# A change to a kernel

A Trainium2 kernel in Tile. Each change is traced through the code before it is run; then its result is given, and at the end why.

## The kernel

This version passes the check below. Parts that the changes do not touch are left out, as marked.

~~~python
from contextlib import ExitStack
import numpy as np
import concourse.bacc as bacc
import concourse.bass as bass
import concourse.tile as tile
from concourse import mybir
from concourse.bass_utils import run_bass_kernel_spmd
from concourse.masks import make_identity
F32 = mybir.dt.float32
F16 = mybir.dt.float16
BF16 = mybir.dt.bfloat16
I32 = mybir.dt.int32
F8 = mybir.dt.float8e4
AF = mybir.ActivationFunctionType
OP = mybir.AluOpType
AX = mybir.AxisListType
PSUM = bass.MemoryType.PSUM
DRAM = bass.MemoryType.DRAM
EPS = 1e-5
D = 64
R = 64
H = 128
DE = 32
BK = 125
CT = 28
UT = 14
RW = 643
GQ = 5
SB = 4
XS = 4096.0
BIG = 1 << 20
class Dims:
    def __init__(self, N, E):
        self.N, self.E = N, E
        self.NB = N // BK
        self.T = -(-E // 128)
        self.EP = self.T * 128
        self.NCH = -(-self.T // CT)
        self.TP = self.NCH * CT
        self.NR = -(-E // RW)
        self.KLR = max(self.EP, self.NR * RW) + 256
        self.GPB = BK // GQ
        self.NG = self.NB * self.GPB
        assert N % BK == 0 and self.NB % 4 == 0
    def tiles(self, c):
        return min(CT, self.T - c * CT)
FIRST = (
# ... lines 48 to 51 left out
WEIGHTS = (
# ... lines 53 to 71 left out
def pack(inp, spec):
    cols = []
    for _, w, rows in spec:
        c = np.zeros((128, w), np.float32)
        for r, v in rows(inp).items():
            c[r : r + v.shape[0]] = v
        cols.append(c)
    return np.concatenate(cols, axis=1)
def host_layout(inp, N, E):
    d = Dims(N, E)
    def pad(a, n, v):
        out = np.full((n,) + a.shape[1:], v, a.dtype)
        out[: a.shape[0]] = a
        return out
    def chunked(a, v):
        a = pad(a, d.EP, v)
        cols = []
        for c in range(d.NCH):
            n = d.tiles(c)
            s = c * CT * 128
            cols.append(a[s : s + n * 128].reshape(128, n))
        return pad(np.concatenate(cols, axis=1).T, d.TP, v).T
    src, dst = inp["src"], inp["dst"]
    ety = inp["edge_type_64"]
    w = inp["edge_weight1"].reshape(-1)
    attr = pad(inp["edge_attr_32"], d.EP, 0)
    dstp = pad(dst, d.EP, BIG)
    djp = np.full((d.NCH, CT * 128), BIG, dst.dtype)
    ajp = np.zeros((d.NCH, DE, CT * 128), attr.dtype)
    for c in range(d.NCH):
        n = d.tiles(c)
        s = c * CT * 128
# ... lines 104 to 131 left out
    )
    return {k: np.ascontiguousarray(v) for k, v in a.items()}
class Gnn:
    def __init__(self, tc, N, E, ap, out, ctx, stop=None):
        self.tc, self.nc, self.d, self.ap, self.out = tc, tc.nc, Dims(N, E), ap, out
        self.ctx = ctx
        self.cp = ctx.enter_context(tc.tile_pool(name="cp", bufs=1))
        self.dr = ctx.enter_context(tc.tile_pool(name="dr", bufs=1, space=DRAM))
    def setup(self):
        nc, d, cp, dr, ap = self.nc, self.d, self.cp, self.dr, self.ap
        def const(name, shape, dt=F32):
            return cp.tile(shape, dt, name=name)
        self.ident = const("ident", [128, 128])
        make_identity(nc, self.ident)
        self.II = const("II", [128, D])
        nc.vector.tensor_add(self.II, self.ident[:, 0:D], self.ident[:, D:128])
        self.II2 = const("II2", [128, 2 * D])
        nc.vector.tensor_copy(self.II2[:, 0:D], self.II)
        nc.vector.tensor_copy(self.II2[:, D : 2 * D], self.II)
        self.iota = const("iota", [128, 128])
        nc.gpsimd.iota(
            self.iota, pattern=[[1, 128]], base=0, channel_multiplier=0,
            allow_small_or_imprecise_dtypes=True,
        )
        self.iota16 = const("iota16", [128, 512], F16)
        nc.gpsimd.iota(
            self.iota16, pattern=[[1, 512]], base=0, channel_multiplier=0,
            allow_small_or_imprecise_dtypes=True,
        )
        self.iotap = const("iotap", [128, 1])
        nc.gpsimd.iota(
            self.iotap, pattern=[[1, 1]], base=0, channel_multiplier=1,
            allow_small_or_imprecise_dtypes=True,
        )
        self.ones = const("ones", [128, 128])
        nc.vector.memset(self.ones, 1.0)
        self.ident8 = const("ident8", [128, 128], F8)
        nc.vector.tensor_copy(self.ident8, self.ident, saturate=False)
        self.m15 = const("m15", [128, 1])
        nc.vector.memset(self.m15, -15.0)
        def unpack(name, spec, eng):
            t = const(name, [128, sum(w for _, w, _ in spec)])
            eng.dma_start(t, ap[name])
            o = 0
            for n, w, _ in spec:
                setattr(self, n, t[:, o : o + w])
                o += w
        unpack("first", FIRST, nc.sync)
        unpack("weights", WEIGHTS, nc.scalar)
        self.compT, self.rw2 = self.compT[:D], self.rw2[:D]
        self.bias, self.mW2T, self.mb2, self.uW1b = (
            t[:D] for t in (self.bias, self.mW2T, self.mb2, self.uW1b)
        )
        self.Wc, self.uW1a = self.Wc[:DE], self.uW1a[: D + 1]
        self.Wm = const("Wm", [H, H])
        self.Wab = const("Wab", [D, 2 * H])
        nc.gpsimd.tensor_copy(self.Wab[:, 0:H], self.Wa[:D])
        nc.gpsimd.tensor_copy(self.Wab[:, H : 2 * H], self.Wb[:D])
        base_bi = const("base_bi", [128, d.NCH], I32)
        nc.scalar.dma_start(base_bi, ap["base"])
        self.base_bi, self.base_i = base_bi, base_bi[0:1, :]
        self.bp = const("bp", [128, d.NCH])
        nc.vector.tensor_scalar(self.bp, base_bi, self.iotap[:, 0:1], None, op0=OP.add)
        self.dl = const("dl", [128, d.TP])
        self.badcol = const("badcol", [128, 20])
        nc.vector.memset(self.badcol, 0.0)
        self.bad = const("bad", [1, 1], I32)
        self.deg = const("deg", [BK, d.NB])
        self.dinv = const("dinv", [BK, d.NB])
        self.din2 = const("din2", [BK, d.NB])
        self.dout2 = const("dout2", [BK, d.NB])
        self.cflag = const("cflag", [128, d.NB, GQ])
        self.rp5 = const("rp5", [1, d.NG], I32)
        self.zt = dr.tile([d.N * R, D], F32, name="zt")
        self.KL = dr.tile([d.KLR, 2], F32, name="KL")
        self.rpd = dr.tile([1, d.N + 128], F32, name="rpd")
        self.rp5d = dr.tile([1, d.NG], I32, name="rp5d")
        self.degd = dr.tile([1, d.N], F32, name="degd")
        self.Cd = [
            dr.tile([BK, SB, d.NB * BK], F8, name=f"Cd{b}") for b in range(d.NB // SB)
        ]
        self.dinvd = dr.tile([1, d.N], F32, name="dinvd")
        self.Pd = dr.tile([d.N, H], F32, name="Pd")
        self.Qd = dr.tile([d.N + 128, H], F32, name="Qd")
        self.x2Td = dr.tile([D, d.N], F32, name="x2Td")
        self.x2d = dr.tile([BK, d.NB * D], F32, name="x2d")
    def prep(self, pp, pool, rowp):
        nc, d, ap = self.nc, self.d, self.ap
        NB = d.NB
        rfi = pool.tile([BK, d.NR], I32, name="rfi")
        nc.scalar.dma_start(rfi, ap["rf"][0:1, :].to_broadcast([BK, d.NR]))
        rff = pool.tile([BK, d.NR], F32, name="rff")
        nc.vector.tensor_copy(rff, rfi)
        nval = pool.tile([BK, NB], F32, name="nval")
# ... lines 226 to 229 left out
        m = pool.tile([BK, NB], F32, name="m")
        scr = pool.tile([BK, max(RW, d.NR)], BF16, name="scr")
        for b in range(NB):
            nc.vector.tensor_scalar(
                scr[:, : d.NR], rff, nval[:, b : b + 1], None, op0=OP.is_lt, op1=OP.add,
                accum_out=m[:, b : b + 1],
            )
            if b % 4 == 3:
                yield
        ridx = pool.tile([BK, NB], I32, name="ridx")
        nc.vector.tensor_scalar(ridx, m, 1.0, 0.0, op0=OP.subtract, op1=OP.max)
        cnt = pool.tile([BK, NB], F32, name="cnt")
        for b in range(NB):
            rif = rowp.tile([BK, RW], F32, name="rif", bufs=3)
# ... lines 244 to 247 left out
            nc.vector.tensor_scalar(
                scr[:, :RW], rif, nval[:, b : b + 1], None, op0=OP.is_lt, op1=OP.add,
                accum_out=cnt[:, b : b + 1],
            )
            if b % 4 == 3:
                yield
        rp = pool.tile([BK, NB], F32, name="rp")
        nc.vector.scalar_tensor_tensor(rp, ridx, float(RW), cnt, op0=OP.mult, op1=OP.add)
        pt = pp.tile([128, 128], F32, name="pt")
        nc.tensor.matmul(pt[:NB, :BK], rp, self.ident[:BK, :BK], start=True, stop=True)
        rpT = pool.tile([NB, BK], F32, name="rpT")
        nc.vector.tensor_copy(rpT, pt[:NB, :BK])
        rpTi = pool.tile([NB, d.GPB], I32, name="rpTi")
        nc.vector.tensor_copy(rpTi, rpT[:, 0::GQ])
        nc.sync.dma_start(self.rp5d.rearrange("o (b g) -> (o b) g", g=d.GPB), rpTi)
        nc.sync.dma_start(self.rp5, self.rp5d)
        nc.sync.dma_start(self.rpd[:, 0 : d.N].rearrange("o (b p) -> (o b) p", p=BK), rpT)
        ce = pool.tile([1, 128], F32, name="ce")
        nc.vector.memset(ce, float(d.E))
        nc.sync.dma_start(self.rpd[:, d.N :], ce)
        rpn = pool.tile([NB, BK], F32, name="rpn")
        nc.sync.dma_start(rpn, self.rpd[:, 1 : d.N + 1].rearrange("o (b p) -> (o b) p", p=BK))
        gs = pool.tile([NB, d.GPB], F32, name="gs")
        nc.vector.tensor_sub(gs, rpn[:, GQ - 1 :: GQ], rpT[:, 0::GQ])
        degT = pool.tile([NB, BK], F32, name="degT")
        nc.vector.tensor_sub(degT, rpn, rpT)
# ... lines 274 to 276 left out
        nc.vector.tensor_scalar(gs, gs, 256.0, None, op0=OP.is_gt)
        nc.vector.tensor_reduce(self.badcol[:NB, 0:1], gs, axis=AX.X, op=OP.max)
        bn = pool.tile([1, d.NCH], I32, name="bn")
        nc.scalar.dma_start(bn, ap["basex"])
        bdf = pool.tile([1, d.NCH], F32, name="bdf")
        nc.vector.tensor_sub(bdf, bn, self.base_i)
        nc.vector.tensor_scalar(bdf, bdf, 127.0, None, op0=OP.is_gt)
        nc.vector.tensor_reduce(self.badcol[0:1, 1:2], bdf, axis=AX.X, op=OP.max)
    def flag(self, pp, pool):
        nc = self.nc
        nc.vector.tensor_reduce(self.badcol[:, 2:3], self.cflag.rearrange("p b i -> p (b i)"), axis=AX.X, op=OP.max)
        bc = pool.tile([128, 1], F32, name="bc")
        nc.vector.tensor_reduce(bc, self.badcol, axis=AX.X, op=OP.max)
        nc.vector.tensor_scalar(bc, bc, 1.0, None, op0=OP.min)
        pt = pp.tile([128, 128], F32, name="pt")
        nc.tensor.matmul(pt[:1, :1], bc, self.ones[:, 0:1], start=True, stop=True)
        nc.vector.tensor_scalar(self.bad, pt[:1, :1], 1.0, None, op0=OP.min)
    def beside_table(self, pp, pool, rowp):
        nc, d, ap = self.nc, self.d, self.ap
# ... lines 296 to 298 left out
        for t0 in range(0, d.TP, q):
            t1 = min(d.TP, t0 + q)
            n = t1 - t0
            sl = slice(t0, t1)
            nc.scalar.dma_start(self.w_t[:, sl], ap["w_t"][:, sl])
            s = rowp.tile([128, q], I32, name="es")
            e = rowp.tile([128, q], I32, name="ee")
            t = rowp.tile([128, q], I32, name="ed")
# ... lines 307 to 320 left out
    def make_dinv(self, pool, pp, degT):
        nc, NB = self.nc, self.d.NB
        nc.sync.dma_start(self.degd.rearrange("o (b p) -> (o b) p", p=BK), degT)
        pt = pp.tile([128, 128], F32, name="pt")
        nc.tensor.matmul(pt[:BK, :NB], degT, self.ident[:NB, :NB], start=True, stop=True)
        nc.vector.tensor_copy(self.deg, pt[:BK, :NB])
        dgT = pool.tile([NB, BK], F32, name="dgT")
        nc.vector.tensor_scalar(dgT, degT, 1.0, 1.0, op0=OP.add, op1=OP.max)
        nc.scalar.activation(dgT, dgT, AF.Sqrt)
        nc.vector.reciprocal(dgT, dgT)
        nc.sync.dma_start(self.dinvd.rearrange("o (b p) -> (o b) p", p=BK), dgT)
        dg = pool.tile([BK, NB], F32, name="dg")
        nc.vector.tensor_scalar(dg, self.deg, 1.0, 1.0, op0=OP.add, op1=OP.max)
        nc.scalar.activation(dg, dg, AF.Sqrt)
        nc.vector.reciprocal(self.dinv, dg)
        mx = pool.tile([BK, 2], F32, name="mx")
        nc.vector.tensor_reduce(mx[:, 0:1], dg, axis=AX.X, op=OP.max)
        nc.vector.tensor_reduce(mx[:, 1:2], self.dinv, axis=AX.X, op=OP.max)
        pt = pp.tile([128, 128], F32, name="pt")
        nc.tensor.matmul(pt[:2, :BK], mx, self.ident[:BK, :BK], start=True, stop=True)
        mr = pool.tile([2, 1], F32, name="mr")
        nc.vector.tensor_reduce(mr, pt[:2, :BK], axis=AX.X, op=OP.max)
        mb = pool.tile([2, 128], F32, name="mb")
        nc.vector.tensor_copy(mb, mr[:, 0:1].to_broadcast([2, 128]))
        sq = pool.tile([128, H], F32, name="sq")
        fr = pool.tile([128, 3], F32, name="fr")
# ... lines 347 to 352 left out
        pt = pp.tile([128, 128], F32, name="pt")
        nc.tensor.matmul(pt[:, 0:3], self.ones, fr, start=True, stop=True)
        nc.tensor.matmul(pt[:, 4:6], mb, self.ident[:2, :2], start=True, stop=True)
        b = pool.tile([128, 6], F32, name="bnd")
        nc.scalar.activation(b[:, 0:3], pt[:, 0:3], AF.Sqrt)
        nc.vector.tensor_copy(b[:, 4:6], pt[:, 4:6])
        t = pool.tile([128, 1], F32, name="bt")
# ... lines 360 to 363 left out
        nc.vector.tensor_scalar(t, t, b[:, 1:2], b[:, 5:6], op0=OP.mult, op1=OP.mult)
        nc.vector.tensor_scalar(t, t, 2.0**-14, 1e-30, op0=OP.mult, op1=OP.max)
        r = pool.tile([128, 1], F32, name="br")
        nc.vector.reciprocal(r, t)
        nc.vector.tensor_scalar(self.din2, self.dinv, r[:BK, :], None, op0=OP.mult)
        nc.vector.tensor_scalar(self.dout2, self.dinv, t[:BK, :], None, op0=OP.mult)
    def keys(self, pool):
# ... lines 371 to 373 left out
        for i in range(-(-d.T // q)):
            a, b = i * q, min(d.T, (i + 1) * q)
            n = b - a
            s = pool.tile([128, q], I32, name="ks", bufs=1)
            nc.scalar.dma_start(s[:, :n], ap["src_n"][:, a:b])
            t = pool.tile([128, q], I32, name="kd", bufs=1)
            nc.scalar.dma_start(t[:, :n], ap["dst_n"][:, a:b])
            u = pool.tile([128, q], I32, name="kx", bufs=1)
            nc.scalar.dma_start(u[:, :n], ap["dstx_n"][:, a:b])
            hi = pool.tile([128, q], I32, name="khi", bufs=1)
# ... lines 384 to 386 left out
            kl = pool.tile([128, q, 2], F32, name="kkl", bufs=1)
# ... lines 388 to 394 left out
            f = pool.tile([128, q], F32, name="kf", bufs=1)
            nc.vector.tensor_tensor(f[:, :n], t[:, :n], u[:, :n], op=OP.is_gt)
            nc.vector.tensor_reduce(self.badcol[:, 3 + i : 4 + i], f[:, :n], axis=AX.X, op=OP.max)
            yield
        npad = d.KLR - d.EP
        pw = -(-npad // 128)
        kp = pool.tile([128, pw, 2], F32, name="kp", bufs=1)
        nc.vector.memset(kp, float(1 << 22))
        full = npad // pw
        nc.scalar.dma_start(
            self.KL[d.EP : d.EP + full * pw, :].rearrange("(p t) v -> p t v", t=pw), kp[:full]
        )
        rest = npad - full * pw
        if rest:
            nc.scalar.dma_start(
                self.KL[d.EP + full * pw :, :].rearrange("(p t) v -> p t v", t=rest), kp[:1, :rest]
            )
    def rel_weights(self, pool, zp, pp):
        nc, d, ap = self.nc, self.d, self.ap
        M1 = self.M1 = pool.tile([2 * D, R, D], BF16, name="M1")
        M3 = self.M3 = pool.tile([2 * D, R, D], BF16, name="M3w")
        lo, up = slice(0, D), slice(D, 2 * D)
        for q in range(8):
            bas = zp.tile([R, 8, 2 * D], F32, name="bas")
            (nc.sync if q % 2 else nc.scalar).dma_start(
                bas.rearrange("b o i -> b (o i)"), self.ap["basis"][:, 1024 * q : 1024 * q + 1024]
            )
            ps = pp.tile([128, 1024], F32, name="zps2")
# ... lines 423 to 426 left out
            w1 = zp.tile([2 * D, 8, R], BF16, name="w1")
# ... lines 428 to 430 left out
            r = zp.tile([2 * D, 8, R], F32, name="wr")
            nc.vector.tensor_tensor(r, pv, w1, op=OP.subtract)
            w2 = zp.tile([2 * D, 8, R], BF16, name="w2")
# ... lines 434 to 436 left out
    def rel_table(self, zp, zb_, pp, beside):
# ... lines 438 to 441 left out
        for g in range(-(-d.N // 512)):
            n0, n1 = 512 * g, min(d.N, 512 * g + 512)
            w = n1 - n0
            xg = zp.tile([2 * D, 512], F32, name="xg")
# ... lines 446 to 448 left out
            x1 = zp.tile([2 * D, 512], BF16, name="zx1")
            nc.scalar.activation(x1[:, :w], xg[:, :w], AF.Copy)
            x3 = zp.tile([2 * D, 512], BF16, name="zx3")
            nc.gpsimd.tensor_copy(x3[lo, :w], x1[lo, :w])
            nc.vector.tensor_tensor(xg[:, :w], xg[:, :w], x1[:, :w], op=OP.subtract)
            x2 = zp.tile([2 * D, 512], BF16, name="zx2")
            nc.scalar.activation(x2[:, :w], xg[:, :w], AF.Copy)
            nc.vector.tensor_tensor(x3[up, :w], xg[up, :w], x2[up, :w], op=OP.subtract)
            for k in range(-(-w // 128)):
                a, b = 128 * k, min(w, 128 * k + 128)
                zb = zb_.tile([128, R * D], F32, name="zb")
                for q in range(4):
                    ps = pp.tile([128, 1024], F32, name="zps2")
# ... lines 462 to 469 left out
                    if q % 2:
                        nc.vector.tensor_copy(o, ps[: b - a, :])
                    else:
                        nc.scalar.activation(o, ps[: b - a, :], AF.Copy)
                nc.sync.dma_start(ztn[n0 + a : n0 + b, :], zb[: b - a, :])
# ... lines 475 to 477 left out
    def residual(self, pp, xg, n0, n1):
        nc = self.nc
        ps = pp.tile([128, 1024], F32, name="zps2")
        nc.tensor.matmul(ps[:, : n1 - n0], self.rw2, xg[:, : n1 - n0], start=True, stop=True)
        nc.scalar.activation(
            self.agg[D:128, n0:n1], ps[D:128, : n1 - n0], AF.Relu, bias=self.resb[D:128, :]
        )
    def layer0(self, jp, gp, sp, kp, cpool, pl, pc):
        nc, d, ap = self.nc, self.d, self.ap
        idx, w = self.idx0, self.w_t
        groups = list(range(d.NG))
        state = {}
        def check():
            if state.get("check"):
                Cf, b, i = state["check"].pop(0)
                n = d.NB * d.GPB
                nc.sync.dma_start(
                    self.Cd[b // SB][:, b % SB, i * n : (i + 1) * n], Cf[:BK, i * n : (i + 1) * n]
                )
                junk = jp.tile([128, n], F8, name="junk")
                nc.scalar.activation(
                    junk, Cf[:, i * n : (i + 1) * n], AF.Relu, bias=self.m15,
                    accum_out=self.cflag[:, b, i : i + 1], saturate=False,
                )
        def count_group(g):
            b, k = divmod(g, d.GPB)
            if k % 4 == 1:
                check()
            if k == 0:
                state["C"] = cpool.tile([128, d.NB, BK], F8, name="C")
            C = state["C"]
            off = nc.sync.value_load(self.rp5[0:1, g : g + 1], min_val=0, max_val=d.KLR - 256)
            t = kp.tile([128, 2, 2], F32, name="kt", bufs=24)
            nc.sync.dma_start(t, self.KL[bass.ds(off, 256), :].rearrange("(p j) v -> p j v", j=2))
            ps = pc.tile([128, GQ * d.NB], F32, name="cps")
            for j in range(2):
                hm = kp.tile([128, GQ * d.NB], BF16, name="hm")
                nc.vector.tensor_scalar(
                    hm, self.iota16[:, : GQ * d.NB], t[:, j, 0:1], float(-GQ * g * d.NB),
                    op0=OP.subtract, op1=OP.is_equal,
                )
                lm = kp.tile([128, 128], BF16, name="lm")
                nc.vector.tensor_scalar(
                    lm, self.iota16[:, :128], t[:, j, 1:2], None, op0=OP.is_equal
                )
                nc.tensor.matmul(ps, lm, hm, start=(j == 0), stop=(j == 1))
            nc.scalar.activation(
                C[:, :, GQ * k : GQ * k + GQ].rearrange("p h d -> p d h"),
                ps.rearrange("p (d h) -> p d h", h=d.NB), AF.Copy, saturate=False,
            )
            if k == d.GPB - 1:
                nc.vector.tensor_tensor(
                    C[:BK, b, :], C[:BK, b, :], self.ident8[:BK, :BK], op=OP.add, saturate=False
                )
                Cf = C.rearrange("p h d -> p (h d)")
                state["check"] = [(Cf, b, i) for i in range(GQ)]
        per = -(-d.NG // max(1, d.NCH - 2))
        for c in range(d.NCH):
            n, t0 = d.tiles(c), c * CT
            G = gp.tile([128, CT, D], F32, name="G")
            for j in range(n):
                nc.gpsimd.indirect_dma_start(
                    out=G[:, j, :], out_offset=None, in_=self.zt,
                    in_offset=bass.IndirectOffsetOnAxis(ap=idx[:, t0 + j : t0 + j + 1], axis=0),
                )
            ps = pl.tile([D, 128], F32, name="aps")
            for u0 in range(0, n, UT):
                m = min(UT, n - u0)
                sl = slice(t0 + u0, t0 + u0 + m)
                S = sp.tile([128, UT, 128], F32, name="S")
                nc.vector.tensor_tensor(
                    S[:, :m, :], self.dl[:, sl].unsqueeze(2).to_broadcast([128, m, 128]),
                    self.iota[:, None, :128].to_broadcast([128, m, 128]), op=OP.is_equal,
                )
                nc.vector.tensor_tensor(
                    G[:, u0 : u0 + m, :], G[:, u0 : u0 + m, :],
                    w[:, sl].unsqueeze(2).to_broadcast([128, m, D]), op=OP.mult,
                )
                for j in range(m):
                    nc.tensor.matmul(
                        ps, G[:, u0 + j, :], S[:, j, :],
                        start=(u0 + j == 0), stop=(u0 + j == n - 1),
                    )
            for g in groups[:per]:
                count_group(g)
            groups = groups[per:]
            off = nc.vector.value_load(self.base_i[0:1, c : c + 1], min_val=0, max_val=d.N - 1)
            a = self.agg[0:D, bass.ds(off, 128)]
            nc.vector.tensor_add(a, a, ps)
        for g in groups:
            count_group(g)
        while state["check"]:
            check()
    def norm(self, pool, y, out, n, tag=""):
        nc = self.nc
        s = pool.tile([BK, n], F32, name="lns" + tag)
        nc.vector.tensor_reduce(s, y, axis=AX.X, op=OP.add)
        nc.vector.tensor_scalar(s, s, 1.0 / D, None, op0=OP.mult)
        nc.vector.tensor_tensor(y, y, s.unsqueeze(2).to_broadcast([BK, n, D]), op=OP.subtract)
        q = pool.tile([BK, n, D], F32, name="lnq" + tag)
        nc.scalar.activation(q, y, AF.Square)
        v = pool.tile([BK, n], F32, name="lnv" + tag)
        nc.vector.tensor_reduce(v, q, axis=AX.X, op=OP.add)
        nc.vector.tensor_scalar(v, v, 1.0 / D, EPS, op0=OP.mult, op1=OP.add)
        nc.scalar.activation(v, v, AF.Sqrt)
        nc.vector.reciprocal(v, v)
        nc.vector.tensor_tensor(out, y, v.unsqueeze(2).to_broadcast([BK, n, D]), op=OP.mult)
    def split2(self, y, dst):
        nc = self.nc
        nc.scalar.activation(dst[:, :, 0:D], y, AF.Copy)
        nc.vector.tensor_tensor(dst[:, :, D : 2 * D], y, dst[:, :, 0:D], op=OP.subtract)
    def finish0(self, pool, wp, pp, pst, table=None):
        nc, d, ap = self.nc, self.d, self.ap
        NB, A, x1 = d.NB, self.agg, self.x1
        NS, W = NB // SB, SB * BK
        nc.scalar.dma_start(x1, ap["x_nb"].rearrange("p (b f) -> p b f", f=D))
        st = pool.tile([128, NS, 6], F32, name="st")
        for s in range(NS):
            sl = slice(s * W, s * W + W)
            nc.scalar.activation(A[0:D, sl], A[0:D, sl], AF.Relu, bias=self.bias)
            ps = pp.tile([128, 512], F32, name="yps")
            nc.tensor.matmul(ps[:, :W], self.II2, A[:, sl], start=True, stop=True)
            nc.vector.bn_stats(st[:, s, :], ps[:, :W])
        mv = pool.tile([128, 2], F32, name="mv0")
        nc.vector.bn_aggr(mv, st)
        rs = pool.tile([128, 1], F32, name="rs0")
# ... lines 604 to 607 left out
        sh = pool.tile([128, 1], F32, name="sh0")
        nc.vector.tensor_tensor(sh, mv[:, 0:1], rs, op=OP.mult)
        nc.vector.tensor_tensor(sh, self.beta, sh, op=OP.subtract)
        dg = pool.tile([128, D], F32, name="dg2")
        nc.vector.tensor_scalar(dg, self.II, rs[:, 0:1], None, op0=OP.mult)
        ps = pst.tile([1, D], F32, name="shp")
        nc.tensor.matmul(ps, sh[:D], self.ident[:D, :D], start=True, stop=True)
        sr = pool.tile([1, D], F32, name="shr")
        nc.vector.tensor_copy(sr, ps)
        dx = pool.tile([BK, NB], F32, name="dx")
        nc.vector.tensor_scalar(dx, self.dinv, XS if table is None else 1.0, None, op0=OP.mult)
        for p0 in range(0, NS, 5):
            p1 = min(NS, p0 + 5)
            n, sl = SB * (p1 - p0), slice(SB * p0, SB * p1)
            y = wp.tile([BK, 5 * SB, D], F32, name="y")
            for s in range(p0, p1):
                ps = pp.tile([128, 512], F32, name="yps")
                pv = ps[:BK, : SB * D].rearrange("p (k f) -> p k f", f=D)
                for k in range(SB):
                    b = SB * s + k
                    nc.tensor.matmul(
                        pv[:, k, :], A[:, BK * b : BK * b + BK], dg, start=True, stop=False
                    )
                    nc.tensor.matmul(pv[:, k, :], self.ones[0:1, :BK], sr, start=False, stop=True)
                nc.vector.tensor_tensor(
                    y[:, SB * (s - p0) : SB * (s - p0) + SB, :], pv,
# ... lines 634 to 640 left out
            if table is None:
                self.split2(y[:, :n, :], self.X2[:, sl, :])
            else:
                nc.sync.dma_start(table.rearrange("(b p) f -> p b f", p=BK)[:, sl, :], y[:, :n, :])
            nc.gpsimd.tensor_tensor(
                xx, xx, self.b2[:BK, None, :].to_broadcast([BK, n, D]), op=OP.add
            )
    def spread(self, src2, cin, pm, epilogue):
        nc, d = self.nc, self.d
        NB, HB, W = d.NB, d.NB // 4, SB * BK
        todo = []
        for s in range(NB // SB):
            ps = pm.tile([128, 512], F32, name="mps")
            marks = {(i + 1) * NB // (len(todo) + 1): f for i, f in enumerate(todo)}
            for half in range(4):
                C = cin.tile([BK, SB, HB, BK], F8, name="Cin")
                nc.sync.dma_start(
                    C.rearrange("p s h d -> p s (h d)"),
                    self.Cd[s][:, :, half * HB * BK : (half + 1) * HB * BK],
                )
                for h in range(HB):
# ... lines 662 to 667 left out
                    )
            todo = epilogue(s, ps[:, :W])
        for f in todo:
            f()
    def first_conv(self, s, ps, pool, pe):
        nc, W = self.nc, SB * BK
        dv = pool.tile([128, W], F32, name="dv")
        nc.scalar.dma_start(dv, self.dinvd[0:1, s * W : s * W + W].to_broadcast([128, W]))
        t = pool.tile([128, W], F32, name="t1")
        nc.vector.scalar_tensor_tensor(t, ps, 1.0 / XS, dv, op0=OP.mult, op1=OP.mult)
        return self.hidden(s, t, pool, pe)
    def hidden(self, s, t, pool, pe, table=None):
        nc, W = self.nc, SB * BK
        K, st = t.shape[0], {}
        def f1():
            ps = pe.tile([128, 512], F32, name="eps")
            nc.tensor.matmul(ps[:, :W], self.W1[:K], t, start=True, stop=True)
            h1 = pool.tile([H, W], F32, name="h1")
            nc.scalar.activation(h1, ps[:, :W], AF.Relu, bias=self.b1)
            st["h1"] = h1
        def f2():
            ps = pe.tile([128, 512], F32, name="eps")
# ... lines 690 to 694 left out
            sl = slice(SB * s, SB * s + SB)
            f = self.din2 if table is None else self.dinv
            m = pool.tile([BK, SB, D], F32, name="m")
            nc.vector.tensor_tensor(
                m, pv, f[:, sl].unsqueeze(2).to_broadcast([BK, SB, D]), op=OP.mult
            )
            if table is None:
                self.split2(m, self.M2[:, sl, :])
            else:
                nc.sync.dma_start(table.rearrange("(b p) f -> p b f", p=BK)[:, sl, :], m)
        return [f1, f2]
    def second_conv(self, s, ps, pool, pe):
        nc, W = self.nc, SB * BK
        t = pool.tile([128, W], F32, name="t1")
        nc.scalar.activation(t, ps, AF.Copy)
        y = pool.tile([BK, SB, D], F32, name="yc")
        def f0():
            ps = pe.tile([128, 512], F32, name="eps")
            pv = ps[:BK, : SB * D].rearrange("p (k f) -> p k f", f=D)
            for k in range(SB):
                nc.tensor.matmul(
                    pv[:, k, :], t[:, BK * k : BK * k + BK], self.II, start=True, stop=True
                )
            sl = slice(SB * s, SB * s + SB)
            nc.vector.tensor_tensor(
                y, pv, self.dout2[:, sl].unsqueeze(2).to_broadcast([BK, SB, D]), op=OP.mult
            )
        return [f0] + self.update1(s, y, pool, pe)
    def update1(self, s, y, pool, pe):
# ... lines 724 to 726 left out
        def f1():
            nc.vector.tensor_tensor(y, y, x, op=OP.add)
            self.norm(pool, y, x, SB)
        def f2():
            ps = pe.tile([128, 512], F32, name="eps")
# ... lines 732 to 736 left out
            xT = pool.tile([D, W], F32, name="xT")
# ... lines 738 to 746 left out
        def f3(i):
            ps = pe.tile([128, 512], F32, name="eps")
# ... lines 749 to 755 left out
            for table, o in ((self.Pd, 0), (self.Qd, H)):
                t = pool.tile([BK, 2, H], F32, name="pq")
# ... lines 758 to 768 left out
    def layer2(self, gp, ap_, sp, qp, pp, pa):
        nc, d, ap = self.nc, self.d, self.ap
        pend = []
        for c in range(d.NCH):
            n, t0 = d.tiles(c), c * CT
            offq = nc.sync.value_load(self.base_i[0:1, c : c + 1], min_val=0, max_val=d.N - 1)
            Q = qp.tile([128, H], F32, name="Q")
            nc.sync.dma_start(Q, self.Qd[bass.ds(offq, 128), :])
            pacc = pa.tile([H, 128], F32, name="pacc")
            for u0 in range(0, n, UT):
                m = min(UT, n - u0)
                sl = slice(t0 + u0, t0 + u0 + m)
                G = gp.tile([128, UT, H], F32, name="G2")
# ... lines 782 to 787 left out
                at = ap_.tile([DE, UT, 128], F32, name="at")
# ... lines 789 to 792 left out
                db = ap_.tile([128, UT * 128], I32, name="db")
# ... lines 794 to 797 left out
                ST = sp.tile([128, UT, 128], F32, name="ST")
# ... lines 799 to 802 left out
                S = sp.tile([128, UT, 128], F32, name="S2")
# ... lines 804 to 807 left out
                for j0 in range(0, m, 4):
                    k = min(4, m - j0)
                    ps = pp.tile([128, 4, H], F32, name="pre")
# ... lines 811 to 817 left out
                    nc.scalar.activation(g, g, AF.Relu)
                def scatter(G=G, S=S, m=m, u0=u0, n=n, pacc=pacc, c=c):
                    for j in range(m):
                        nc.tensor.matmul(
                            pacc, G[:, j, :], S[:, j, :],
                            start=(u0 + j == 0), stop=(u0 + j == n - 1),
                        )
                    if u0 + m == n:
                        off = nc.vector.value_load(
                            self.base_i[0:1, c : c + 1], min_val=0, max_val=d.N - 1
                        )
                        a = self.agg[:, bass.ds(off, 128)]
                        nc.vector.tensor_add(a, a, pacc)
# ... lines 831 to 835 left out
    def merge(self, pp):
        nc = self.nc
        ps = pp.tile([128, 512], F32, name="pB")
        nc.tensor.matmul(ps[:, :H], self.mW2T, self.uW1b, start=True, stop=True)
        nc.vector.tensor_copy(self.Wm, ps[:, :H])
        ps = pp.tile([128, 512], F32, name="pB")
        nc.tensor.matmul(ps[: D + 1, :H], self.mb2, self.uW1b, start=True, stop=True)
        nc.vector.tensor_copy(self.uW1a[D : D + 1, :], ps[D : D + 1, :H])
    def finish2(self, pool, p2, p3):
        nc, d, W = self.nc, self.d, SB * BK
        NS = d.NB // SB
        self.merge(p2)
        for p0 in range(0, NS, 2):
            p1 = min(NS, p0 + 2)
            n, sl = SB * (p1 - p0), slice(SB * p0, SB * p1)
            y = pool.tile([BK, 2 * SB, D], F32, name="y3")
            x2 = pool.tile([BK, 2 * SB, D], F32, name="x2f")
# ... lines 853 to 856 left out
            for s in range(p0, p1):
                xT = pool.tile([D + 1, W], F32, name="xT2")
                nc.sync.dma_start(xT[:D], self.x2Td[:, W * s : W * s + W])
                nc.sync.dma_start(xT[D : D + 1], self.degd[:, W * s : W * s + W])
                pB = p2.tile([H, 512], F32, name="pB")
# ... lines 862 to 865 left out
                u1 = pool.tile([H, W], F32, name="u1")
                nc.scalar.activation(u1, pB[:, :W], AF.Relu, bias=self.ub1)
                pC = p3.tile([BK, SB, D], F32, name="pC")
# ... lines 869 to 875 left out
            m = pool.tile([BK, n], F32, name="m3_")
# ... lines 877 to 879 left out
            sq = pool.tile([BK, 2 * SB, D], F32, name="sq3")[:, :n, :]
            nc.scalar.activation(sq, y, AF.Square)
            v = pool.tile([BK, n], F32, name="v3")
            nc.vector.tensor_reduce(v, sq, axis=AX.X, op=OP.add)
            r = pool.tile([BK, n], F32, name="r3")
# ... lines 885 to 890 left out
            q = pool.tile([BK, n], F32, name="q3")
# ... lines 892 to 897 left out
            o = pool.tile([BK, 2 * SB, D], F32, name="o3")[:, :n, :]
# ... lines 899 to 902 left out
    def slow_sum(self, width, messages, gp, sp, pq):
        nc, tc, d = self.nc, self.tc, self.d
        nk = self.agg.shape[1] // 128
        kb = gp.tile([128, nk], F32, name="kb")
# ... lines 907 to 911 left out
        with tc.For_i(0, d.NCH, 1) as c:
            dc = gp.tile([128, CT], I32, name="dc")
            nc.sync.dma_start(dc, self.ap["dst_t"][:, bass.ds(c * CT, CT)])
            di = gp.tile([128, CT, 128], F32, name="di")
# ... lines 916 to 919 left out
            M = messages(c, dc, gp)
            with tc.For_i(0, nk, 1) as k:
                S = sp.tile([128, CT, 128], F32, name="Ss")
                nc.vector.tensor_scalar(S, di, kb[:, bass.ds(k, 1)], None, op0=OP.is_equal)
                ps = pq.tile([128, 128], F32, name="sps")
# ... lines 925 to 931 left out
    def gathered(self, table, idx, G, width):
        for j in range(CT):
            self.nc.gpsimd.indirect_dma_start(
                out=G[:, j, 0:width], out_offset=None, in_=table,
                in_offset=bass.IndirectOffsetOnAxis(ap=idx[:, j : j + 1], axis=0),
            )
    def general(self):
        nc, tc, d, ap = self.nc, self.tc, self.d, self.ap
        NB, tp = d.NB, tc.tile_pool
        Xd = self.dr.tile([d.N, D], F32, name="Xd")
        Md = self.dr.tile([d.N, D], F32, name="Md")
        self.general_parts(Xd, Md)
    def general_parts(self, Xd, Md):
        nc, tc, d, ap = self.nc, self.tc, self.d, self.ap
        NB, tp = d.NB, tc.tile_pool
        def chunk(name, c, gp, dt=I32):
            t = gp.tile([128, CT], dt, name="s_" + name)
            nc.sync.dma_start(t, ap[name][:, bass.ds(c * CT, CT)])
            return t
        def messages0(c, dc, gp):
            s, e, w = chunk("src_t", c, gp), chunk("et_t", c, gp), chunk("w_t", c, gp, F32)
            nc.vector.scalar_tensor_tensor(s, s, float(R), e, op0=OP.mult, op1=OP.add)
            G = gp.tile([128, CT, D + 1], F32, name="sG")
            nc.vector.memset(G[:, :, D : D + 1], 1.0)
            self.gathered(self.zt, s, G, D)
            nc.vector.tensor_tensor(
                G[:, :, 0:D], G[:, :, 0:D], w.unsqueeze(2).to_broadcast([128, CT, D]), op=OP.mult
            )
            return G
        def messages1(table):
            def f(c, dc, gp):
                s = chunk("src_t", c, gp)
                G = gp.tile([128, CT, D], F32, name="sG")
                self.gathered(table, s, G, D)
                return G
            return f
        def messages2(c, dc, gp):
            s = chunk("src_t", c, gp)
            dx = gp.tile([128, CT], I32, name="dx")
            nc.vector.tensor_scalar(dx, dc, float(d.N - 1), None, op0=OP.min)
            at = gp.tile([DE, CT, 128], F32, name="sat")
            nc.sync.dma_start(
# ... lines 974 to 976 left out
            G = gp.tile([128, CT, H], F32, name="sG2")
            Gq = gp.tile([128, CT, H], F32, name="sGq")
# ... lines 979 to 981 left out
            for j0 in range(0, CT, 4):
                ps = self.pre_ps.tile([128, 4, H], F32, name="spre")
# ... lines 984 to 986 left out
                nc.vector.tensor_tensor(g, g, ps, op=OP.add)
            nc.vector.tensor_scalar(G, G, 0.0, None, op0=OP.max)
            return G
        def summed(width, messages):
            with ExitStack() as c1:
                gp = c1.enter_context(tp(name="sg", bufs=1))
                sp = c1.enter_context(tp(name="ss", bufs=2))
                pq = c1.enter_context(tp(name="sq", bufs=2, space=PSUM))
                self.pre_ps = c1.enter_context(tp(name="sq2", bufs=2, space=PSUM))
                self.slow_sum(width, messages, gp, sp, pq)
        nk = -(-d.N // 128)
        with ExitStack() as c0:
            aggp = c0.enter_context(tp(name="saggp", bufs=1))
            self.agg = aggp.tile([128, nk * 128], F32, name="sagg")
            self.x1 = aggp.tile([BK, NB, D], F32, name="sx1")
            summed(D + 1, messages0)
            nc.sync.dma_start(self.degd, self.agg[D : D + 1, 0 : d.N])
            with ExitStack() as c1:
                pool = c1.enter_context(tp(name="sd", bufs=1))
                zp = c1.enter_context(tp(name="sdz", bufs=2))
                pp = c1.enter_context(tp(name="sdp", bufs=2, space=PSUM))
                degT = pool.tile([NB, BK], F32, name="sdegT")
                nc.sync.dma_start(degT, self.degd.rearrange("o (b p) -> (o b) p", p=BK))
                self.make_dinv(pool, pp, degT)
                for n0 in range(0, d.N, 512):
                    n1 = min(d.N, n0 + 512)
                    xg = zp.tile([D, 512], F32, name="sxg")
                    nc.sync.dma_start(xg[:, : n1 - n0], ap["xT"][:, n0:n1])
                    self.residual(pp, xg, n0, n1)
            with ExitStack() as c1:
                pool = c1.enter_context(tp(name="sf0", bufs=1))
                wp = c1.enter_context(tp(name="sf0w", bufs=1))
                pp = c1.enter_context(tp(name="sf0p", bufs=4, space=PSUM))
                pst = c1.enter_context(tp(name="sf0s", bufs=1, space=PSUM))
                self.finish0(pool, wp, pp, pst, table=Xd)
            for table, stages in ((Xd, 1), (Md, 2)):
                summed(D, messages1(table))
                with ExitStack() as c1:
                    ep = c1.enter_context(tp(name="sep", bufs=2))
                    pe = c1.enter_context(tp(name="spe", bufs=2, space=PSUM))
                    W = SB * BK
                    for s in range(NB // SB):
                        own = ep.tile([BK, SB, D], F32, name="own")
# ... lines 1030 to 1032 left out
                        ps = pe.tile([128, 512], F32, name="eps")
# ... lines 1034 to 1040 left out
                        y = ep.tile([BK, SB, D], F32, name="yc")
# ... lines 1042 to 1047 left out
                        if stages == 2:
                            todo = self.update1(s, y, ep, pe)
                        else:
                            ps = pe.tile([128, 512], F32, name="eps")
# ... lines 1052 to 1056 left out
                            t = ep.tile([D, W], F32, name="t1")
                            nc.vector.tensor_copy(t, ps[:D, :W])
                            todo = self.hidden(s, t, ep, pe, table=Md)
                        for f in todo:
                            f()
            summed(H, messages2)
            with ExitStack() as c1:
                pool = c1.enter_context(tp(name="sf2", bufs=2))
                p2 = c1.enter_context(tp(name="sf2b", bufs=2, space=PSUM))
                p3 = c1.enter_context(tp(name="sf2c", bufs=2, space=PSUM))
                self.finish2(pool, p2, p3)
    def run(self):
        nc, tc, d, ap = self.nc, self.tc, self.d, self.ap
        NB = d.NB
        tp = tc.tile_pool
        self.setup()
        with ExitStack() as c0:
            aggp = c0.enter_context(tp(name="aggp", bufs=1))
            self.agg = aggp.tile([128, d.N + 128], F32, name="agg0")
# ... lines 1076 to 1078 left out
            self.idx0 = edgep.tile([128, d.TP], I32, name="idx0")
            self.w_t = edgep.tile([128, d.TP], F32, name="w_t")
            with ExitStack() as c1:
                p1 = c1.enter_context(tp(name="pz", bufs=1))
                pz = c1.enter_context(tp(name="psz", bufs=3, space=PSUM))
                pr = c1.enter_context(tp(name="psr", bufs=2, space=PSUM))
                with tp(name="wz", bufs=2) as wz:
                    self.rel_weights(p1, wz, pz)
                zp = c1.enter_context(tp(name="zp", bufs=2))
# ... lines 1088 to 1090 left out
            with ExitStack() as c1:
                jp = c1.enter_context(tp(name="l0", bufs=1))
                gp = c1.enter_context(tp(name="l0g", bufs=3))
                sp = c1.enter_context(tp(name="l0s", bufs=2))
                kp = c1.enter_context(tp(name="l0k", bufs=6))
                cpool = c1.enter_context(tp(name="l0c", bufs=2))
                pl = c1.enter_context(tp(name="l0p", bufs=2, space=PSUM))
                pc = c1.enter_context(tp(name="l0q", bufs=4, space=PSUM))
                with tc.manual_schedule(engines={mybir.EngineType.DVE, mybir.EngineType.SP}):
                    self.layer0(jp, gp, sp, kp, cpool, pl, pc)
            edges.close()
            with tp(name="fl", bufs=1) as fl, tp(name="flp", bufs=1, space=PSUM) as flp:
                self.flag(flp, fl)
            l1 = ExitStack()
            l1p = l1.enter_context(tp(name="l1", bufs=1, side="right"))
            self.x1 = l1p.tile([BK, NB, D], F32, name="x1")
            self.X2 = l1p.tile([BK, NB, 2 * D], F16, name="X2")
            with ExitStack() as c1:
                pool = c1.enter_context(tp(name="f0", bufs=1))
                wp = c1.enter_context(tp(name="f0w", bufs=2))
                pp = c1.enter_context(tp(name="f0p", bufs=4, space=PSUM))
                pst = c1.enter_context(tp(name="f0s", bufs=1, space=PSUM))
                self.finish0(pool, wp, pp, pst)
        with ExitStack() as c1:
            m2p = c1.enter_context(tp(name="m2p", bufs=1))
            self.M2 = m2p.tile([BK, NB, 2 * D], F16, name="M2")
            cin = c1.enter_context(tp(name="cin", bufs=5))
            ep = c1.enter_context(tp(name="ep", bufs=2))
            pm = c1.enter_context(tp(name="pm", bufs=3, space=PSUM))
            pe = c1.enter_context(tp(name="pe1", bufs=4, space=PSUM))
            self.spread(self.X2, cin, pm, lambda s, ps: self.first_conv(s, ps, ep, pe))
            zq = m2p.tile([128, H], F32, name="zq")
# ... lines 1123 to 1126 left out
        with ExitStack() as c0:
            aggp = c0.enter_context(tp(name="aggp2", bufs=1))
            self.agg = aggp.tile([128, d.N + 128], F32, name="agg2")
            nc.vector.memset(self.agg, 0.0)
            self.srci = aggp.tile([128, d.TP], I32, name="srci")
            nc.sync.dma_start(self.srci, ap["src_t"])
            with ExitStack() as c1:
                gp = c1.enter_context(tp(name="l2g", bufs=4))
                ap_ = c1.enter_context(tp(name="l2a", bufs=2))
                sp = c1.enter_context(tp(name="l2s", bufs=2))
                qp = c1.enter_context(tp(name="l2q", bufs=3))
                pp = c1.enter_context(tp(name="l2p", bufs=4, space=PSUM))
                pa = c1.enter_context(tp(name="l2b", bufs=2, space=PSUM))
                with tc.manual_schedule(engines={mybir.EngineType.DVE, mybir.EngineType.SP}):
                    self.layer2(gp, ap_, sp, qp, pp, pa)
            with ExitStack() as c1:
                pool = c1.enter_context(tp(name="f2", bufs=2))
                p2 = c1.enter_context(tp(name="f2b", bufs=2, space=PSUM))
                p3 = c1.enter_context(tp(name="f2c", bufs=2, space=PSUM))
                self.finish2(pool, p2, p3)
        bad = nc.values_load(self.bad[0:1, 0:1], min_val=0, max_val=1)
        with tc.If(bad > 0):
            self.general()
def gnn(tc, N, E, ap, out):
    with ExitStack() as ctx:
        Gnn(tc, N, E, ap, out, ctx).run()
def kernel(**inputs):
    inp = {k: np.asarray(v) for k, v in inputs.items()}
    N, E = inp["x"].shape[0], inp["src"].shape[0]
    arrays = host_layout(inp, N, E)
    nc = bacc.Bacc("TRN2", target_bir_lowering=False, num_devices=1)
    aps = {
        k: nc.dram_tensor("in_" + k, a.shape, mybir.dt.from_np(a.dtype), kind="ExternalInput").ap()
        for k, a in arrays.items()
    }
    out = nc.dram_tensor("out", (BK, N // BK * D), F32, kind="ExternalOutput").ap()
    with tile.TileContext(nc) as tc:
        gnn(tc, N, E, aps, out)
    r = run_bass_kernel_spmd(nc, [{"in_" + k: a for k, a in arrays.items()}], core_ids=[0])
    o = r.results[0]["out"]
    return np.ascontiguousarray(o.reshape(BK, N // BK, D).transpose(1, 0, 2)).reshape(N, D)
~~~

## The check

Each version is built for the chip and then run in the instruction-level simulator with its race detector on. The run must end, and the outputs must be finite and agree with the reference within bounds. A version can fail by a data race, a semaphore race, a deadlock, NaN or inf, wrong values, a read of memory that it has not written, or a refusal by the build. The simulator fills memory that was never written with NaN and refuses most reads of bytes that still belong to an earlier tile. Tile gives a tile its slot at its first write; tiles of one tag take their slots in the order in which the code first writes them, while other ready work may be reordered; a deadlock over slots is found when the kernel is built. The race detector takes semaphore waits and drains, with what follows from them, as order. Queue order serves between TensorE's matmuls and transposes, except in the row-tile case below; on another engine it does not order a compute instruction's write after an earlier compute instruction's read, whatever the distance. It also counts as data races, when nothing orders them, two engines on one PSUM bank and 32-partition quadrant, reads included; two matmuls from different row tiles of one tiling mode into one bank and quadrant; and two Pool instructions in which different Q7 cores both read or both write the same 16 partitions, the cores being counted from each operand's start partition. A wait on an engine's compute instruction covers its earlier compute instructions. Most reads of SBUF or PSUM bytes last written under another tensor's name are refused, padding included.

## Change 1, to the kernel above

~~~diff
--- before.py
+++ after.py
@@ -200,7 +200,7 @@
         self.dinv = const("dinv", [BK, d.NB])
         self.din2 = const("din2", [BK, d.NB])
         self.dout2 = const("dout2", [BK, d.NB])
-        self.cflag = const("cflag", [128, d.NB, GQ])
+        self.cflag = const("cflag", [128, d.NB, 10])
         self.rp5 = const("rp5", [1, d.NG], I32)
         self.zt = dr.tile([d.N * R, D], F32, name="zt")
         self.KL = dr.tile([d.KLR, 2], F32, name="KL")
@@ -487,21 +487,29 @@
         idx, w = self.idx0, self.w_t
         groups = list(range(d.NG))
         state = {}
+        NP = 10
+        n8 = -(-d.NB * BK // NP)
+        def diagonal():
+            C, b = state["done"]
+            nc.vector.tensor_tensor(
+                C[:BK, b, :], C[:BK, b, :], self.ident8[:BK, :BK], op=OP.add, saturate=False
+            )
+            Cf = C.rearrange("p h d -> p (h d)")
+            state["check"] = [(Cf, b, i) for i in range(NP)]
         def check():
-            if state.get("check"):
-                Cf, b, i = state["check"].pop(0)
-                n = d.NB * d.GPB
-                nc.sync.dma_start(
-                    self.Cd[b // SB][:, b % SB, i * n : (i + 1) * n], Cf[:BK, i * n : (i + 1) * n]
-                )
-                junk = jp.tile([128, n], F8, name="junk")
-                nc.scalar.activation(
-                    junk, Cf[:, i * n : (i + 1) * n], AF.Relu, bias=self.m15,
-                    accum_out=self.cflag[:, b, i : i + 1], saturate=False,
-                )
+            Cf, b, i = state["check"].pop(0)
+            a, e = i * n8, min(d.NB * BK, (i + 1) * n8)
+            nc.sync.dma_start(self.Cd[b // SB][:, b % SB, a:e], Cf[:BK, a:e])
+            junk = jp.tile([128, n8], F8, name="junk")
+            nc.scalar.activation(
+                junk[:, : e - a], Cf[:, a:e], AF.Relu, bias=self.m15,
+                accum_out=self.cflag[:, b, i : i + 1], saturate=False,
+            )
         def count_group(g):
             b, k = divmod(g, d.GPB)
-            if k % 4 == 1:
+            if b and k == 2:
+                diagonal()
+            if b and k > 2 and k % 2 and state["check"]:
                 check()
             if k == 0:
                 state["C"] = cpool.tile([128, d.NB, BK], F8, name="C")
@@ -511,12 +519,12 @@
             nc.sync.dma_start(t, self.KL[bass.ds(off, 256), :].rearrange("(p j) v -> p j v", j=2))
             ps = pc.tile([128, GQ * d.NB], F32, name="cps")
             for j in range(2):
-                hm = kp.tile([128, GQ * d.NB], BF16, name="hm")
+                hm = kp.tile([128, GQ * d.NB], BF16, name="hm", bufs=10)
                 nc.vector.tensor_scalar(
                     hm, self.iota16[:, : GQ * d.NB], t[:, j, 0:1], float(-GQ * g * d.NB),
                     op0=OP.subtract, op1=OP.is_equal,
                 )
-                lm = kp.tile([128, 128], BF16, name="lm")
+                lm = kp.tile([128, 128], BF16, name="lm", bufs=10)
                 nc.vector.tensor_scalar(
                     lm, self.iota16[:, :128], t[:, j, 1:2], None, op0=OP.is_equal
                 )
@@ -525,13 +533,8 @@
                 C[:, :, GQ * k : GQ * k + GQ].rearrange("p h d -> p d h"),
                 ps.rearrange("p (d h) -> p d h", h=d.NB), AF.Copy, saturate=False,
             )
-            if k == d.GPB - 1:
-                nc.vector.tensor_tensor(
-                    C[:BK, b, :], C[:BK, b, :], self.ident8[:BK, :BK], op=OP.add, saturate=False
-                )
-                Cf = C.rearrange("p h d -> p (h d)")
-                state["check"] = [(Cf, b, i) for i in range(GQ)]
-        per = -(-d.NG // max(1, d.NCH - 2))
+            state["done"] = (C, b)
+        per = -(-d.NG // max(1, d.NCH - 1))
         for c in range(d.NCH):
             n, t0 = d.tiles(c), c * CT
             G = gp.tile([128, CT, D], F32, name="G")
@@ -541,7 +544,7 @@
                     in_offset=bass.IndirectOffsetOnAxis(ap=idx[:, t0 + j : t0 + j + 1], axis=0),
                 )
             ps = pl.tile([D, 128], F32, name="aps")
-            for u0 in range(0, n, UT):
+            def weigh(u0):
                 m = min(UT, n - u0)
                 sl = slice(t0 + u0, t0 + u0 + m)
                 S = sp.tile([128, UT, 128], F32, name="S")
@@ -553,19 +556,25 @@
                     G[:, u0 : u0 + m, :], G[:, u0 : u0 + m, :],
                     w[:, sl].unsqueeze(2).to_broadcast([128, m, D]), op=OP.mult,
                 )
-                for j in range(m):
-                    nc.tensor.matmul(
-                        ps, G[:, u0 + j, :], S[:, j, :],
-                        start=(u0 + j == 0), stop=(u0 + j == n - 1),
-                    )
-            for g in groups[:per]:
-                count_group(g)
-            groups = groups[per:]
+                return [(u0 + j, S[:, j, :]) for j in range(m)]
+            def products(todo):
+                for j, S in todo:
+                    nc.tensor.matmul(ps, G[:, j, :], S, start=(j == 0), stop=(j == n - 1))
+            todo = weigh(0)
+            for i in range(per):
+                if i == per // 3 and n > UT:
+                    todo += weigh(UT)
+                if groups:
+                    count_group(groups.pop(0))
+                k = min(len(todo), 2) if i < per - 1 else len(todo)
+                products(todo[:k])
+                todo = todo[k:]
             off = nc.vector.value_load(self.base_i[0:1, c : c + 1], min_val=0, max_val=d.N - 1)
             a = self.agg[0:D, bass.ds(off, 128)]
             nc.vector.tensor_add(a, a, ps)
         for g in groups:
             count_group(g)
+        diagonal()
         while state["check"]:
             check()
     def norm(self, pool, y, out, n, tag=""):
@@ -1095,8 +1104,8 @@
                 kp = c1.enter_context(tp(name="l0k", bufs=6))
                 cpool = c1.enter_context(tp(name="l0c", bufs=2))
                 pl = c1.enter_context(tp(name="l0p", bufs=2, space=PSUM))
-                pc = c1.enter_context(tp(name="l0q", bufs=4, space=PSUM))
-                with tc.manual_schedule(engines={mybir.EngineType.DVE, mybir.EngineType.SP}):
+                pc = c1.enter_context(tp(name="l0q", bufs=6, space=PSUM))
+                with tc.manual_schedule():
                     self.layer0(jp, gp, sp, kp, cpool, pl, pc)
             edges.close()
             with tp(name="fl", bufs=1) as fl, tp(name="flp", bufs=1, space=PSUM) as flp:
~~~

### Trace

**Step 1. The diff in order.**
- `setup`: `cflag` goes from `[128, d.NB, GQ]` (5 columns per block) to 10.
- `layer0`: new `NP = 10`, `n8 = -(-d.NB * BK // NP)`. New `diagonal()` adds `ident8` on DVE into `C[:BK, b, :]` and fills `state["check"]`, taking `C, b` from `state["done"]`.
- `check()`: pieces of `n8` bytes per partition; DMA to `Cd`, ACT Relu into `junk`, accumulator to `cflag`.
- `count_group`: `diagonal()` at `b and k == 2`; `check()` at odd `k > 2`. The old block at `k == d.GPB - 1` is removed and `state["done"] = (C, b)` takes its place.
- Tags `hm` and `lm`: 6 slots to 10.
- `per`: divisor `NCH - 2` becomes `NCH - 1`.
- Chunk loop: `weigh` and `products` replace the inner loop; matmuls are interleaved with count groups.
- After the loop: a last `diagonal()`, then the remaining checks.
- `run`: PSUM pool `l0q` goes from 4 to 6 slots; `manual_schedule()` names no engines.

**Step 2. PSUM and SBUF room.** `pl` has one tag with `bufs=2`, and `pc` one tag with `bufs=6`. A `[D, 128]` F32 tile pads to one bank, and `cps` holds `GQ * NB` floats, at most 512 because it is compared with a slice of `iota16`. That makes 2 + 6 = 8 banks of 8. The earlier pools `psz` and `psr` live in `c1`, which closes before. In SBUF, `lm` grows by 4 × 256 = 1024 bytes; `hm` by 4 × 10 × NB bytes; `cflag` by 20 × NB bytes; `junk` shrinks. With NB at most 102 the growth is about 7 KiB. N and E are not printed, so no total can be formed, and nothing here points at a refusal.

**Step 3. Weighing and products.** For a full chunk n = 28. `weigh(0)` scales G columns 0 to 13 and returns 14 pairs; `weigh(14)` at `i == per // 3` adds the rest; the last trip of `i` drains the list. Thus `start` is on j = 0, `stop` on j = 27, in that order. S has two slots: each chunk takes both, and the next chunk's `weigh(0)` comes after all matmuls of the previous chunk in program order, so its release does not depend on a later instruction. `ps` and `G` in the closures are rebound only after the chunk drains. The `aps` group and `cps` group are separate tiles, hence separate banks, so interleaved `start` flags do not clear each other's bits; the Trainium skill gives the clearing region as one bank by the quadrants written. This hunk closes.

**Step 4. Does a block get through all its checks?** GPB = 125 / 5 = 25, so k runs 0 to 24. Checks are called at k = 3, 5, ..., 23, which is 11 chances for 10 pieces. The list is emptied before the next block's k = 2. The piece bounds cover `NB * BK` bytes with the `min`. The count is sufficient, so the schedule of checks itself is sound if the list names the right block.

**Step 5. Which tile does `diagonal()` receive?** The intent readable from `if b and k == 2` is that the previous block's counts, finished at k = 24, are handled early in the next block. The supply is `state["done"] = (C, b)`. Its indentation is that of `count_group`'s body: the `if k == d.GPB - 1:` above it was deleted, and no condition replaces it. So it runs at the end of every group.

By hand:
- b = 0, k = 0: `state["C"]` becomes C0; ACT writes `C0[:, :, 0:5]`; done = (C0, 0).
- b = 0, k = 2: `b` is 0, so no call.
- b = 0, k = 24: ACT writes `C0[:, :, 120:125]`; done = (C0, 0).
- b = 1, k = 0: `state["C"]` becomes C1, the second slot of tag `C`; ACT writes `C1[:, :, 0:5]`; done = (C1, 1).
- b = 1, k = 1: ACT writes `C1[:, :, 5:10]`; done = (C1, 1).
- b = 1, k = 2: `diagonal()` runs before this group's writes and reads done = (C1, 1), not (C0, 0).

**Step 6. What does that call read?** The DVE add reads `C[:BK, b, :]`, which is `C1[:125, 1, :]`, all 125 bytes per partition. Written so far are bytes 0 to 9 of that row. Bytes 10 to 124 would be written by groups k = 2 to 24, all later in the code. Could anything else fill them? C1 is created in `count_group` by `cpool.tile`, no memset of it is printed there, and its only writers are the ACT copy to `C[:, :, GQ * k : GQ * k + GQ]` and this add. The lines of `layer0` are all shown.

Could scheduling rescue it by moving the ACT copies forward? Tile tracks the accesses in the order written: the later ACT writes overlap the add's output and must follow it. With `manual_schedule()` the engines keep code order too. So the read precedes the writes on every schedule.

**Step 7. What do the bytes hold?** `cpool` opens in a region where the previous scope's pools (`pz`, `zp` and others, closed with their `ExitStack`) may have stood. Those bytes are either an earlier tile's, whose read the simulator refuses, or never written at all, filled with NaN. Both are a read of bytes that C1 never wrote, and no semaphore or race is needed for it.

**Step 8. Later effects.** Had that read passed, `check()` at k = 3 would read `Cf[:, 0:n8]` of C1 with only 15 of each 125 columns written, another such read, and send it to `Cd`. C0 would never be stored: `Cd[0][:, 0, :]` stays unwritten and `spread` loads from `Cd`. Row 0 of `cflag` would also be unwritten before `flag` reduces it. The later groups would then overwrite the added diagonal entries beyond column 9. The last `diagonal()` after the loop alone sees a finished tile. All of these come after the read in step 6.

**Step 9. Weighing.** PSUM is exactly full and legal, the interleaved accumulation holds, and the check count fits. The fault is the unconditional `state["done"] = (C, b)`, which hands `diagonal()` the block still being counted. At b = 1, k = 2 (NB is a multiple of 4, so block 1 exists) the DVE add reads 115 of 125 columns that C1 has not received. It is certain on every schedule and precedes the missing stores. The forecast is a refused read of unwritten or stale tile bytes.

Verdict before the run: it reads memory that it has not written, or goes out of bounds (chance of passing: 3 in 100).

### Result

The version read memory that it had not written, or went out of bounds.

~~~text
RuntimeError: Attempt to read data for sbuf tensor C_6042 (id: 706) accessed memory that's potentially conflicting with
  - zb_5096 (line 459, 
~~~

## Trying a fix

Steps 5 to 7 found this: `diagonal()` at b = 1, k = 2 gets the unfinished C1. The message's `C_6042` (id 706) is that tile, and `zb_5096`, line 459, the earlier tile beneath; the message is cut there. The repair must publish `(C, b)` only at k = 24.

~~~diff
--- before.py
+++ after.py
@@ -534,5 +534,6 @@
                 ps.rearrange("p (d h) -> p d h", h=d.NB), AF.Copy, saturate=False,
             )
-            state["done"] = (C, b)
+            if k == d.GPB - 1:
+                state["done"] = (C, b)
         per = -(-d.NG // max(1, d.NCH - 1))
         for c in range(d.NCH):
~~~

At k = 2 `diagonal()` now receives the previous block, whose 125 columns are all written; its ten checks run by k = 21, before its slot is taken again two blocks later. The last call takes block NB - 1. Eight PSUM banks stay full, and all engines keep code order. The remaining risk is a slot deadlock, which seems small. Chance of passing: 91 in 100.

The patched version passed the check.

The run confirms that the one-line guard cures the fault and keeps the postponed add, the ten pieces and the interleaving; on a chip the patched version was not run. The cause's "must publish `(C, b)` only at k = 24" is too narrow: saving the old `state["C"]` with its block number at k = 0, before the new tile replaces it, would serve too, if the last block is also saved after the loop, before the last `diagonal()`. The forecast's "all engines keep code order" rests on `manual_schedule()`, which no printed line defines; the run does not prove it.

## Why change 1 failed

The rule is the checker's: most reads of bytes that still belong to an earlier tile are refused. The printed part of the message does not name the reading instruction; it is likely the DVE add. In the original kernel `if k == d.GPB - 1:` enclosed the add itself, so it met only a finished tile.

On a chip (not run) the code settles that the first block's counts never reach `Cd`, from which `spread` loads, and that checks see half-counted tiles, so the main path would be harmed.

The trace in hindsight. Steps 5 and 6 decided it, and their recount holds.

Step 8's "only 15 of each 125 columns written" is too broad: had the add passed, it would itself have filled all 125 columns of row 1 on 125 partitions. Where the first piece reaches row 1, the 15 holds only for the other rows and, in row 1, for partitions 125 to 127.

Step 6's remark that with `manual_schedule()` the engines keep code order is a guess about the builder; the overlap dependency carries that step without it.

The result settles step 7's doubt between stale and never-written bytes: the bytes belonged to an earlier tile. Step 8's missing store of the first block comes from the same line, and the patched version does not have it.

To carry over. When a change postpones work on a finished tile to the next block's loop, check that the postponed call receives a handle to the finished tile, and run the first groups of the second block by hand, up to that call, to see which tile it gets.
